# A change to a kernel

A Trainium2 kernel in Tile. Each change is traced through the code before it is run; then its result is given, and at the end why.

## The kernel

This version passes the check below.

~~~python
from contextlib import ExitStack
import concourse.bass as bass
import concourse.tile as tile
from concourse import mybir
from concourse.masks import make_identity
from concourse._compat import with_exitstack
F32 = mybir.dt.float32
I32 = mybir.dt.int32
AF = mybir.ActivationFunctionType
ALU = mybir.AluOpType
AX = mybir.AxisListType
PSUM = bass.MemoryType.PSUM
DRAM = bass.MemoryType.DRAM
P = 128
EPS = 1e-5
HEADS = 4
FFN_ITERS = 30
G = 4
WIN = 32
WIN2 = 160
ABREAST = 5
APART = 5
ROWS = 16
@with_exitstack
def gps_layer(
    ctx: ExitStack,
    tc: tile.TileContext,
    x: bass.AP,
    src: bass.AP,
    dst: bass.AP,
    edge_weight: bass.AP,
    gnn_weight: bass.AP,
    wq: bass.AP,
    wk: bass.AP,
    wv: bass.AP,
    wo: bass.AP,
    bo: bass.AP,
    ln_k_g: bass.AP,
    ln_k_b: bass.AP,
    ln_v_g: bass.AP,
    ln_v_b: bass.AP,
    ffn_ln_w: bass.AP,
    ffn_ln_b: bass.AP,
    ffn_W: bass.AP,
    ffn_b: bass.AP,
    out: bass.AP,
):
    nc = tc.nc
    N, C = x.shape
    E = src.shape[0]
    KC = C // P
    D = C // HEADS
    NT = -(-N // P)
    TAIL = N - (NT - 1) * P
    groups = [(t0, min(G, NT - t0)) for t0 in range(0, NT, G)]
    const = ctx.enter_context(tc.tile_pool(name="const", bufs=1))
    big = ctx.enter_context(tc.tile_pool(name="big", bufs=1))
    dram = ctx.enter_context(tc.tile_pool(name="dram", bufs=1, space=DRAM))
    p_a = ctx.enter_context(tc.tile_pool(name="p_a", bufs=1, space=PSUM))
    p_t = ctx.enter_context(tc.tile_pool(name="p_t", bufs=2, space=PSUM))
    lists = ctx.enter_context(tc.tile_pool(name="lists", bufs=1))
    ge = ctx.enter_context(tc.tile_pool(name="gnn2", bufs=2))
    gx = ctx.enter_context(tc.tile_pool(name="gnnx", bufs=ROWS))
    early = ExitStack()
    first = early.enter_context(tc.tile_pool(name="first", bufs=1))
    def rows_io(ap, tl, t0, nt, load, eng):
        full = nt if (t0 + nt) * P <= N else nt - 1
        parts = []
        if full:
            parts.append((tl[:, :full, :], ap[t0 * P : (t0 + full) * P, :].rearrange("(g p) c -> p g c", p=P)))
        if full < nt:
            parts.append((tl[:TAIL, full, :], ap[(t0 + full) * P : N, :]))
        for s, d in parts:
            if load:
                eng.dma_start(out=s, in_=d)
            else:
                eng.dma_start(out=d, in_=s)
    def load_rows(ap, tl, t0, nt, eng):
        if (t0 + nt) * P > N:
            nc.vector.memset(tl[:, nt - 1, :], 0.0)
        rows_io(ap, tl, t0, nt, True, eng)
    ident = const.tile([P, P], F32, name="ident")
    make_identity(nc, ident)
    mhalf = const.tile([P, 8], F32, name="mhalf")
    nc.gpsimd.memset(mhalf, -0.5)
    def row_all(name, ap, width):
        t = first.tile([P, width], F32, name=name)
        nc.sync.dma_start(out=t, in_=ap.rearrange("(o c) -> o c", o=1).to_broadcast([P, width]))
        return t
    bo_r = row_all("bo_r", bo, C)
    lnw_r = row_all("lnw_r", ffn_ln_w, C)
    lnb_r = row_all("lnb_r", ffn_ln_b, C)
    lk = first.tile([D + 1, P // D, P], F32, name="lk")
    rv = first.tile([D + 1, D], F32, name="rv")
    gcol = first.tile([D, 2], F32, name="gcol")
    nc.vector.memset(lk, 0.0)
    for i, ap in enumerate((ln_k_g, ln_v_g)):
        nc.sync.dma_start(out=gcol[:, i : i + 1], in_=ap.rearrange("(p o) -> p o", o=1))
    for s in range(P // D):
        nc.vector.tensor_scalar(lk[:D, s, s * D : (s + 1) * D], ident[:D, :D], gcol[:, 0:1], None, ALU.mult)
        nc.sync.dma_start(out=lk[D : D + 1, s, s * D : (s + 1) * D], in_=ln_k_b.rearrange("(o c) -> o c", o=1))
    nc.vector.tensor_scalar(rv[:D, :], ident[:D, :D], gcol[:, 1:2], None, ALU.mult)
    nc.sync.dma_start(out=rv[D : D + 1, :], in_=ln_v_b.rearrange("(o c) -> o c", o=1))
    def rstd_of(pool, var, shape, scale, name):
        ve = pool.tile(shape, F32, name=name + "_ve")
        nc.vector.tensor_scalar(ve, var, scale, EPS, ALU.mult, ALU.add)
        rs = pool.tile(shape, F32, name=name + "_rs")
        nc.gpsimd.tensor_tensor(rs, ve, mhalf[:, : shape[1]], ALU.pow)
        return rs
    def ln_stats(pool, tl, nt, name):
        st = pool.tile([P, G, 6], F32, name=name + "_st")
        mv = pool.tile([P, G, 2], F32, name=name + "_mv")
        for j in range(nt):
            nc.vector.bn_stats(st[:, j, :], tl[:, j, :])
        for j in range(nt):
            nc.vector.bn_aggr(mv[:, j, :], st[:, j, :])
        return mv, rstd_of(pool, mv[:, :nt, 1], [P, nt], 1.0, name)
    wkv = first.tile([P, KC, 2 * C], F32, name="wkv")
    wg = const.tile([P, KC, C], F32, name="wg")
    nc.sync.dma_start(out=wg, in_=gnn_weight.rearrange("(k p) c -> p k c", p=P))
    wq_n = first.tile([P, KC, C], F32, name="wq_n")
    nc.sync.dma_start(out=wq_n, in_=wq.rearrange("(k p) c -> p k c", p=P))
    woT = first.tile([P, KC, C], F32, name="woT")
    w2 = const.tile([P, KC, C], F32, name="w2")
    with tc.tile_pool(name="prep", bufs=2) as prep:
        def transposed(dest, nat):
            for k in range(KC):
                pt = p_t.tile([P, C], F32, name="pt")
                for m in range(KC):
                    nc.tensor.transpose(pt[:, m * P : (m + 1) * P], nat[:, m, k * P : (k + 1) * P], ident)
                nc.vector.tensor_copy(dest[:, k, :], pt)
        for dest, ap in ((wkv[:, :, :C], wk), (wkv[:, :, C:], wv), (woT, wo)):
            nat = prep.tile([P, KC, C], F32, name="nat")
            nc.sync.dma_start(out=nat, in_=ap.rearrange("(k p) c -> p k c", p=P))
            if ap is not wo:
                cm = prep.tile([P, KC], F32, name="cm")
                nc.vector.tensor_reduce(cm, nat, AX.X, ALU.add)
                nc.vector.tensor_scalar(cm, cm, 1.0 / C, None, ALU.mult)
                nc.vector.tensor_tensor(nat, nat, cm[:, :, None].to_broadcast([P, KC, C]), ALU.subtract)
            transposed(dest, nat)
        wh = wkv.rearrange("p k (h d) -> p (k h) d", d=D)
        hm = prep.tile([P, KC * 2 * HEADS], F32, name="hm")
        nc.vector.tensor_reduce(hm, wh, AX.X, ALU.add)
        nc.vector.tensor_scalar(hm, hm, 1.0 / D, None, ALU.mult)
        nc.vector.tensor_tensor(wh, wh, hm[:, :, None].to_broadcast([P, KC * 2 * HEADS, D]), ALU.subtract)
        nat = prep.tile([P, KC, C], F32, name="nat")
        nc.sync.dma_start(out=nat, in_=ffn_W.rearrange("(k p) c -> p k c", p=P))
        b_c = prep.tile([P, KC], F32, name="b_c")
        for k in range(KC):
            nc.sync.dma_start(out=b_c[:, k : k + 1], in_=ffn_b[k * P : (k + 1) * P].rearrange("(p o) -> p o", o=1))
        wl = prep.tile([P, KC, C], F32, name="wl")
        nc.vector.tensor_tensor(wl, nat, lnb_r[:, None, :].to_broadcast([P, KC, C]), ALU.mult)
        wb = prep.tile([P, KC], F32, name="wb")
        nc.vector.tensor_reduce(wb, wl, AX.X, ALU.add)
        nc.vector.tensor_add(wb, wb, b_c)
        ws = prep.tile([P, KC, C], F32, name="ws")
        nc.vector.tensor_tensor(ws, nat, lnw_r[:, None, :].to_broadcast([P, KC, C]), ALU.mult)
        wm = prep.tile([P, KC], F32, name="wm")
        nc.vector.tensor_reduce(wm, ws, AX.X, ALU.add)
        nc.vector.tensor_sub(wm, wb, wm)
        nc.vector.tensor_scalar(wm, wm, 1.0 / C, None, ALU.mult)
        for k in range(KC):
            nc.vector.tensor_scalar(ws[:, k, :], ws[:, k, :], wm[:, k : k + 1], None, ALU.add)
        transposed(w2, ws)
    EC = E // P
    ER = E - EC * P
    NE = EC + (1 if ER else 0)
    Q = P // WIN
    NQ = -(-NE // Q)
    STEP = Q * P * N // E
    assert STEP * E == Q * P * N and STEP % 4 == 0
    OFF = STEP // 2 - WIN2 // 2
    def win(q):
        return min(max(q * STEP + OFF, 0), N - WIN2)
    src_i = lists.tile([P, NE], I32, name="src_i")
    dst_f = first.tile([P, NE], F32, name="dst_f")
    ew = lists.tile([P, NE], F32, name="ew")
    rel = lists.tile([P, NE], F32, name="rel")
    ewl = first.tile([P, NE], F32, name="ewl")
    relq = lists.tile([P, NQ], F32, name="relq")
    flag_i = first.tile([1, 1], I32, name="flag_i")
    iota_f = lists.tile([P, WIN2], F32, name="iota_f")
    nc.gpsimd.iota(iota_f, pattern=[[1, WIN2]], base=0, channel_multiplier=0, allow_small_or_imprecise_dtypes=True)
    with tc.tile_pool(name="eprep", bufs=2) as ep:
        tq = ep.tile([P, P // Q], F32, name="tq", bufs=1)
        nc.gpsimd.iota(
            tq, pattern=[[-Q, P // Q]], base=0, channel_multiplier=1, allow_small_or_imprecise_dtypes=True
        )
        mq0 = ep.tile([P, P // Q], F32, name="mq0", bufs=1)
        nc.vector.tensor_scalar(mq0, tq, -0.5, None, ALU.is_gt)
        mq = ep.tile([P, P // Q], F32, name="mq", bufs=1)
        nc.vector.scalar_tensor_tensor(mq, tq, float(Q) - 0.5, mq0, op0=ALU.is_lt, op1=ALU.mult)
        tj = ep.tile([P, P // Q], F32, name="tj", bufs=1)
        nc.vector.tensor_tensor(tj, tq, mq, ALU.mult)
        jt = ep.tile([P, 1], F32, name="jt", bufs=1)
        nc.vector.tensor_reduce(jt, tj, AX.X, ALU.add)
        wt = ep.tile([P, P], F32, name="wt", bufs=1)
        for j in range(Q):
            nc.vector.tensor_scalar(
                wt[:, j * WIN : (j + 1) * WIN], jt.to_broadcast([P, WIN]), float(j), None, ALU.is_equal
            )
        wcol = ep.tile([P, 1], F32, name="wcol", bufs=1)
        for j in range(Q):
            nc.gpsimd.iota(
                wcol[j * WIN : (j + 1) * WIN], pattern=[[0, 1]], base=0, channel_multiplier=1,
                allow_small_or_imprecise_dtypes=True,
            )
        w0q = ep.tile([P, NQ], F32, name="w0q", bufs=1)
        nc.gpsimd.iota(w0q, pattern=[[STEP, NQ]], base=OFF, channel_multiplier=0, allow_small_or_imprecise_dtypes=True)
        nc.vector.tensor_scalar(w0q, w0q, 0.0, float(N - WIN2), ALU.max, ALU.min)
        for dest, ap, dt in ((src_i, src, I32), (dst_f, dst, I32), (ew, edge_weight, F32)):
            for t0 in range(0, NE, P):
                full = min(P, EC - t0)
                cols = min(P, NE - t0)
                nat = ep.tile([P, P], dt, name="nat" if dt == F32 else "nat_i")
                if cols > full:
                    nc.gpsimd.memset(nat, 0)
                    nc.sync.dma_start(out=nat[full:cols, :ER], in_=ap[EC * P :].rearrange("(o e) -> o e", o=1))
                nc.sync.dma_start(
                    out=nat[:full, :], in_=ap[t0 * P : (t0 + full) * P].rearrange("(t p) -> t p", p=P)
                )
                if dt != F32:
                    nf = ep.tile([P, P], F32, name="nat")
                    nc.vector.tensor_copy(nf[:cols], nat[:cols])
                    nat = nf
                pe = p_t.tile([P, P], F32, name="pt")
                nc.tensor.transpose(pe[:, :cols], nat[:cols, :], ident[:cols, :cols])
                nc.vector.tensor_copy(dest[:, t0 : t0 + cols], pe[:, :cols])
                if dest is dst_f:
                    nr = ep.tile([P, P], F32, name="nr")
                    nc.vector.tensor_scalar(nr[:cols], nat[:cols], nat[:cols, 0:1], None, ALU.subtract)
                    pr = p_t.tile([P, P], F32, name="pt")
                    nc.tensor.transpose(pr[:, :cols], nr[:cols, :], ident[:cols, :cols])
                    nc.vector.tensor_copy(rel[:, t0 : t0 + cols], pr[:, :cols])
                    nq = -(-cols // Q)
                    bq = ep.tile([P, P // Q], F32, name="bq")
                    nc.vector.tensor_scalar(bq[:cols, :nq], mq[:cols, :nq], nat[:cols, 0:1], None, ALU.mult)
                    pq = p_t.tile([P, P // Q], F32, name="pt")
                    nc.tensor.matmul(pq[:, :nq], lhsT=wt[:cols, :], rhs=bq[:cols, :nq], start=True, stop=True)
                    nc.vector.scalar_tensor_tensor(
                        relq[:, t0 // Q : t0 // Q + nq], pq[:, :nq], wcol, w0q[:, t0 // Q : t0 // Q + nq],
                        op0=ALU.add, op1=ALU.subtract,
                    )
        w0 = ep.tile([P, NQ * Q], F32, name="w0", bufs=1)
        nc.vector.tensor_copy(w0.rearrange("p (q j) -> p q j", j=Q), w0q[:, :, None].to_broadcast([P, NQ, Q]))
        w0 = w0[:, :NE]
        nc.vector.tensor_sub(w0, dst_f, w0)
        outs = ep.tile([P, NE], F32, name="outs", bufs=1)
        outs2 = ep.tile([P, NE], F32, name="outs2", bufs=1)
        nc.vector.tensor_scalar(outs, rel, 0.0, None, ALU.is_lt)
        nc.vector.scalar_tensor_tensor(outs2, rel, float(WIN) - 0.5, outs, op0=ALU.is_gt, op1=ALU.add)
        nc.vector.scalar_tensor_tensor(outs, w0, -0.5, outs2, op0=ALU.is_lt, op1=ALU.add)
        nc.vector.scalar_tensor_tensor(outs2, w0, float(WIN2) - 0.5, outs, op0=ALU.is_gt, op1=ALU.add)
        nc.vector.tensor_scalar(outs, outs2, 1.0, None, ALU.min)
        if ER:
            nc.gpsimd.affine_select(
                outs[:, EC:], outs[:, EC:], pattern=[[0, 1]], compare_op=ALU.is_ge, fill=0.0, base=ER - 1,
                channel_multiplier=-1,
            )
        nc.vector.tensor_tensor(ewl, ew, outs, ALU.mult)
        cnt1 = ep.tile([P, 1], F32, name="cnt1", bufs=1)
        nc.vector.tensor_reduce(cnt1, outs, AX.X, ALU.add)
        ones = ep.tile([P, 1], F32, name="ones", bufs=1)
        nc.vector.memset(ones, 1.0)
        pcnt = p_t.tile([1, 1], F32, name="pt")
        nc.tensor.matmul(pcnt, lhsT=cnt1, rhs=ones, start=True, stop=True)
        nc.vector.tensor_copy(flag_i, pcnt)
    xnd = dram.tile([N, C], F32, name="xnd")
    acc = dram.tile([N + P, C], F32, name="acc")
    accw = dram.tile([NT * P, C], F32, name="accw")
    def zeroed(rows, pool, eng):
        z = pool.tile([P, 1024], F32, name="z", bufs=1)
        nc.vector.memset(z, 0.0)
        flat = rows.rearrange("n c -> (n c)").rearrange("(p f) -> p f", p=P)
        for o in range(0, flat.shape[1], 1024):
            n = min(1024, flat.shape[1] - o)
            eng.dma_start(out=flat[:, o : o + n], in_=z[:, :n])
    xnT = [big.tile([P, nt, KC, P], F32, name=f"big{i}") for i, (t0, nt) in enumerate(groups)]
    mix = const.tile([P, KC, C], F32, name="mix")
    with ExitStack() as ph:
        w2p = ph.enter_context(tc.tile_pool(name="w1", bufs=2))
        for gi, (t0, nt) in enumerate(groups):
            xt = w2p.tile([P, G, C], F32, name="xt")
            load_rows(x, xt, t0, nt, nc.sync)
            mv, rs = ln_stats(w2p, xt, nt, "x")
            xng = w2p.tile([P, G, C], F32, name="xng")
            for j in range(nt):
                nc.vector.tensor_scalar(
                    xng[:, j, :], xt[:, j, :], mv[:, j, 0:1], rs[:, j : j + 1], ALU.subtract, ALU.mult
                )
            rows_io(xnd, xng, t0, nt, False, nc.scalar)
            for j0 in range(0, nt, 2):
                n = min(2, nt - j0)
                pt = p_t.tile([P, 2, KC, P], F32, name="pt")
                for j in range(n):
                    for k in range(KC):
                        nc.tensor.transpose(pt[:, j, k, :], xng[:, j0 + j, k * P : (k + 1) * P], ident)
                nc.scalar.activation(xnT[gi][:, j0 : j0 + n], pt[:, :n], AF.Copy, bias=1.0)
        zeroed(accw, w2p, nc.sync)
    n_out = nc.values_load(flag_i[0:1, 0:1], min_val=0, max_val=E)
    with tc.If(n_out > 0):
        with ExitStack() as pg_:
            gp = pg_.enter_context(tc.tile_pool(name="gnn", bufs=2))
            p_g = pg_.enter_context(tc.tile_pool(name="p_g", bufs=2, space=PSUM))
            zeroed(acc, gp, nc.sync)
            rowno = gp.tile([P, 1], F32, name="rowno", bufs=1)
            nc.gpsimd.iota(
                rowno, pattern=[[0, 1]], base=N, channel_multiplier=1, allow_small_or_imprecise_dtypes=True
            )
            jp = gp.tile([P, P], I32, name="jp", bufs=1)
            nc.gpsimd.iota(jp, pattern=[[1, P]], base=0, channel_multiplier=-1)
            below = gp.tile([P, P], F32, name="below", bufs=1)
            nc.vector.tensor_scalar(below, jp, 0.0, None, ALU.is_lt)
            for t in range(NE):
                rows = P if t < EC else ER
                xg = gp.tile([P, C], F32, name="xg")
                nc.gpsimd.indirect_dma_start(
                    out=xg[:rows], out_offset=None, in_=xnd,
                    in_offset=bass.IndirectOffsetOnAxis(ap=src_i[:rows, t : t + 1], axis=0),
                )
                d = dst_f[:rows, t : t + 1]
                pb = p_t.tile([P, P], F32, name="pt")
                nc.tensor.transpose(pb[:, :rows], d.to_broadcast([rows, P]), ident[:rows, :rows])
                junk = gp.tile([P, P], F32, name="junk")
                cnt = gp.tile([P, 1], F32, name="cnt")
                nc.vector.scalar_tensor_tensor(
                    junk[:rows, :rows], pb[:rows, :rows], d, below[:rows, :rows], op0=ALU.is_equal,
                    op1=ALU.mult, accum_out=cnt[:rows],
                )
                sel = gp.tile([P, P], F32, name="sel")
                nc.vector.tensor_scalar(
                    sel[:rows, :rows], pb[:rows, :rows], d, ewl[:rows, t : t + 1], ALU.is_equal, ALU.mult
                )
                move = gp.tile([P, 1], F32, name="move")
                nc.vector.tensor_sub(move[:rows], rowno[:rows], d)
                nc.vector.scalar_tensor_tensor(
                    move[:rows], cnt[:rows], 0.5, move[:rows], op0=ALU.is_gt, op1=ALU.mult
                )
                idx = gp.tile([P, 1], I32, name="idx")
                nc.vector.tensor_tensor(idx[:rows], move[:rows], d, ALU.add)
                pg = p_g.tile([P, C], F32, name="pg")
                nc.tensor.matmul(pg[:rows], lhsT=sel[:rows, :rows], rhs=xg[:rows], start=True, stop=True)
                ms = gp.tile([P, C], F32, name="ms")
                nc.scalar.copy(ms[:rows], pg[:rows])
                nc.gpsimd.indirect_dma_start(
                    out=acc, out_offset=bass.IndirectOffsetOnAxis(ap=idx[:rows, 0:1], axis=0),
                    in_=ms[:rows], in_offset=None, compute_op=ALU.add,
                )
            for gi, (t0, nt) in enumerate(groups):
                ac = gp.tile([P, G, C], F32, name="ac", bufs=1)
                load_rows(acc, ac, t0, nt, nc.sync)
                for j in range(nt):
                    pt = p_t.tile([P, KC, P], F32, name="pt")
                    for k in range(KC):
                        nc.tensor.transpose(pt[:, k, :], ac[:, j, k * P : (k + 1) * P], ident)
                    aT = gp.tile([P, KC, P], F32, name="aT")
                    nc.scalar.copy(aT, pt)
                    pg = p_g.tile([P, C], F32, name="pg")
                    for k in range(KC):
                        nc.tensor.matmul(
                            pg, lhsT=aT[:, k, :], rhs=wg[:, k, :], start=(k == 0), stop=(k == KC - 1)
                        )
                    nc.vector.tensor_copy(ac[:, j, :], pg)
                rows_io(accw, ac, t0, nt, False, nc.sync)
    SLOTS = 4
    pa = p_a.tile([P, KC, SLOTS * P], F32, name="pa")
    nc.vector.memset(pa, 0.0)
    last_of = [max(q for q in range(NQ) if win(q) < (j + 1) * P and win(q) + WIN2 > j * P) for j in range(NT)]
    class Edges:
        gathered = 0
        summed = 0
        added = 0
        freed = 0
        xg, sel, pq, sq, aT = {}, {}, {}, {}, {}
    ed = Edges()
    def gathers(n):
        while n and ed.gathered < min(NE, ed.summed * Q + ROWS):
            t = ed.gathered
            ed.xg[t] = gx.tile([P, C], F32, name="xg")
            nc.gpsimd.indirect_dma_start(
                out=ed.xg[t], out_offset=None, in_=xnd,
                in_offset=bass.IndirectOffsetOnAxis(ap=src_i[:, t : t + 1], axis=0),
            )
            ed.gathered += 1
            n -= 1
    def selections(q):
        t0, nt = q * Q, min(Q, NE - q * Q)
        se = ge.tile([P, Q, WIN], F32, name="se", bufs=1)
        nc.vector.tensor_tensor(
            se[:, :nt, :], rel[:, t0 : t0 + nt, None].to_broadcast([P, nt, WIN]),
            iota_f[:, None, :WIN].to_broadcast([P, nt, WIN]), ALU.is_equal,
        )
        sel = ge.tile([P, Q, WIN], F32, name="sel", bufs=3)
        nc.vector.tensor_tensor(
            sel[:, :nt, :], se[:, :nt, :], ew[:, t0 : t0 + nt, None].to_broadcast([P, nt, WIN]), ALU.mult
        )
        selq = ge.tile([P, WIN2], F32, name="selq", bufs=3)
        nc.vector.tensor_tensor(
            selq, relq[:, q : q + 1].to_broadcast([P, WIN2]), iota_f, ALU.is_equal
        )
        ed.sel[q] = (sel, selq)
    def sum_quad():
        q = ed.summed
        nt = min(Q, NE - q * Q)
        pq = p_t.tile([P, C], F32, name="pt")
        for j in range(nt):
            nc.tensor.matmul(
                pq[j * WIN : (j + 1) * WIN, :], lhsT=ed.sel[q][0][:, j, :], rhs=ed.xg.pop(q * Q + j),
                start=True, stop=True, tile_position=(0, j * WIN),
            )
        ed.pq[q] = pq
        ed.summed += 1
    def copy_quads():
        for q in sorted(ed.pq):
            rows = min(Q, NE - q * Q) * WIN
            sq = ge.tile([P, C], F32, name="sq")
            nc.scalar.copy(sq[:rows], ed.pq.pop(q)[:rows])
            ed.sq[q] = (rows, sq)
    def add_quads():
        for q in sorted(ed.sq):
            rows, sq = ed.sq.pop(q)
            _, selq = ed.sel.pop(q)
            n0, n1 = win(q), win(q) + WIN2
            cuts = [n0] + [c for c in range(0, NT * P, SLOTS * P) if n0 < c < n1] + [n1]
            for lo, hi in zip(cuts, cuts[1:]):
                c = lo % (SLOTS * P)
                for k in range(KC):
                    nc.tensor.matmul(
                        pa[:, k, c : c + hi - lo], lhsT=sq[:rows, k * P : (k + 1) * P],
                        rhs=selq[:rows, lo - n0 : hi - n0], start=False, stop=(q == NQ - 1), skip_group_check=True,
                    )
            ed.added += 1
    def free_nodes():
        while ed.freed < NT and last_of[ed.freed] < ed.added:
            j = ed.freed
            gi = j // G
            if gi not in ed.aT:
                ed.aT[gi] = ge.tile([P, KC, G * P], F32, name="aT", bufs=3)
            c, d = (j % SLOTS) * P, (j % G) * P
            nc.scalar.copy(ed.aT[gi][:, :, d : d + P], pa[:, :, c : c + P])
            nc.vector.memset(pa[:, :, c : c + P], 0.0)
            ed.freed += 1
    ctx.enter_context(tc.manual_schedule())
    with ExitStack() as ph:
        w1p = ph.enter_context(tc.tile_pool(name="w1b", bufs=1))
        w3p = ph.enter_context(tc.tile_pool(name="w1s", bufs=3))
        p_kv = ph.enter_context(tc.tile_pool(name="p_kv", bufs=3, space=PSUM))
        p_acc = ph.enter_context(tc.tile_pool(name="p_acc", bufs=1, space=PSUM))
        eps_t = w1p.tile([P, 1], F32, name="eps_t")
        nc.vector.memset(eps_t, EPS)
        kns = [w1p.tile([P, 2 * HEADS, D + 1], F32, name=f"kn{i}") for i in range(3)]
        for kn in kns:
            nc.vector.memset(kn[:, :, D:], 1.0)
        pacc = p_acc.tile([D + 1, HEADS, D + 1], F32, name="pacc")
        def kv_product(t):
            kn = kns[t % 3]
            rows = TAIL if t == NT - 1 else P
            for h in range(HEADS):
                nc.tensor.matmul(
                    pacc[:, h, :], lhsT=kn[:rows, h, :], rhs=kn[:rows, HEADS + h, :],
                    start=(t == 0 and h == 0), stop=(t == NT - 1 and h == HEADS - 1), skip_group_check=True,
                )
        gathers(ROWS)
        for t in range(NT + 2):
            copy_quads()
            free_nodes()
            if t < NT:
                gi, j = t // G, t % G
                pkv = p_kv.tile([P, 2 * HEADS, D], F32, name="pkv")
                for k in range(KC):
                    nc.tensor.matmul(
                        pkv.rearrange("p h d -> p (h d)"), lhsT=xnT[gi][:, j, k, :], rhs=wkv[:, k, :],
                        start=(k == 0), stop=(k == KC - 1),
                    )
                sq = w3p.tile([P, 2 * HEADS, D], F32, name="sq")
                nc.scalar.activation(sq, pkv, AF.Square)
                v8 = w3p.tile([P, 2 * HEADS], F32, name="v8")
                nc.vector.tensor_reduce(v8, sq, AX.X, ALU.add)
                sd8 = w3p.tile([P, 2 * HEADS], F32, name="sd8")
                nc.scalar.activation(sd8, v8, AF.Sqrt, bias=eps_t, scale=1.0 / D)
            if t % 2 == 1:
                selections(ed.summed)
            if t < NT:
                rs8 = w3p.tile([P, 2 * HEADS], F32, name="rs8")
                nc.vector.reciprocal(rs8, sd8)
                nc.vector.tensor_tensor(
                    kns[t % 3][:, :, :D], pkv, rs8[:, :, None].to_broadcast([P, 2 * HEADS, D]), ALU.mult
                )
            if t >= 2:
                kv_product(t - 2)
            add_quads()
            if t % 2 == 1:
                sum_quad()
                gathers(Q)
        psum_kv = w1p.tile([D + 1, HEADS, D + 1], F32, name="psum_kv")
        nc.vector.tensor_copy(psum_kv, pacc)
        bd = w1p.tile([P, KC, P], F32, name="bd")
        nc.vector.memset(bd, 0.0)
        for h in range(KC):
            pbd = p_kv.tile([P, P], F32, name="pkv")
            for s in range(P // D):
                r = slice(s * D, (s + 1) * D)
                hd = h * (P // D) + s
                py = p_kv.tile([D + 1, P], F32, name="pkv")
                nc.tensor.matmul(py, lhsT=psum_kv[:, hd, :], rhs=lk[:, s, :], start=True, stop=True)
                y = w3p.tile([D + 1, P], F32, name="y")
                nc.vector.tensor_copy(y, py)
                nc.tensor.matmul(pbd[:, r], lhsT=y, rhs=rv, start=True, stop=True)
                nc.vector.tensor_scalar(bd[r, h, r], pbd[r, r], 1.0 / N, None, ALU.mult)
        at = w1p.tile([P, KC, C], F32, name="at")
        am = w1p.tile([P, KC], F32, name="am")
        for h in range(KC):
            pm = p_kv.tile([P, C], F32, name="pkv")
            nc.tensor.matmul(pm, lhsT=bd[:, h, :], rhs=wq_n[:, h, :], start=True, stop=True)
            nc.vector.tensor_copy(at[:, h, :], pm)
        nc.vector.tensor_reduce(am, at, AX.X, ALU.add)
        nc.vector.tensor_scalar(am, am, 1.0 / C, None, ALU.mult)
        nc.vector.tensor_tensor(at, at, am[:, :, None].to_broadcast([P, KC, C]), ALU.subtract)
        for m in range(KC):
            pm = p_kv.tile([P, C], F32, name="pkv")
            for h in range(KC):
                nc.tensor.matmul(
                    pm, lhsT=at[:, h, m * P : (m + 1) * P], rhs=woT[:, h, :], start=(h == 0), stop=(h == KC - 1)
                )
            nc.vector.scalar_tensor_tensor(mix[:, m, :], bo_r, 1.0 / C, pm, op0=ALU.mult, op1=ALU.add)
    early.close()
    base = [b.rearrange("p g k n -> p g (k n)") for b in xnT]
    def plan():
        T_PASS, T_MATRIX, T_QUAD, T_GATHER, T_POW, T_CHAIN = 4.7, 3.7, 2.0, 1.3, 1.2, 14.0
        now, pool = 0.0, 0.0
        quads, got, started = ed.summed, ed.gathered, []
        whole, based = [], {}
        active, mixed, steps, k = {}, 0, [], 0
        landed = {}
        summed, passes = 0, 0
        while len(based) < len(groups) or active or len(started) < len(groups):
            item, nq, cost, start = None, 0, 0.0, None
            while summed < len(groups) and quads > last_of[min((summed + 1) * G, NT) - 1]:
                whole.append(summed)
                summed += 1
            ready = [g for g, (last, it, at) in active.items() if last + APART <= k and at <= now + 1.0]
            if mixed < min(len(groups), summed + 1):
                item, cost = ("mix", mixed), T_MATRIX
                mixed += 1
            elif whole:
                item, cost = ("W", whole.pop(0)), T_MATRIX
                based[item[1]] = k
            elif ready:
                if len(started) < len(groups):
                    g = min(ready, key=lambda g: (active[g][0], g))
                else:
                    g = min(ready, key=lambda g: (active[g][1], active[g][0]))
                it = active[g][1]
                passes += 1
                item, cost = ("pass", g, it), T_PASS
                if it == FFN_ITERS - 1:
                    del active[g]
                else:
                    active[g] = (k, it + 1, now + T_CHAIN)
                pool = max(pool, now) + T_POW
            if len(active) < ABREAST and len(started) in based and based[len(started)] + 3 <= k:
                start = len(started)
                started.append(start)
                active[start] = (k, 0, now + 8.0)
            ahead = G * P / STEP * (ABREAST + 1.2 + passes / FFN_ITERS)
            while quads < min(NQ, ahead) and nq < (1 if item else 2):
                while got < min(NE, quads * Q + ROWS):
                    pool = max(pool, now - 6.0) + T_GATHER
                    landed[got] = pool + 2.0
                    got += 1
                if max(landed.get(t, 0.0) for t in range(quads * Q, min(NE, (quads + 1) * Q))) > now + cost:
                    break
                quads += 1
                nq += 1
                cost += T_QUAD
            steps.append((item, nq, start))
            now += max(cost, 1.0)
            k += 1
        return steps
    ph = ctx
    hp = ph.enter_context(tc.tile_pool(name="ffh", bufs=ABREAST))
    fp = ph.enter_context(tc.tile_pool(name="ffw", bufs=2))
    p_o = ph.enter_context(tc.tile_pool(name="pf_o", bufs=2, space=PSUM))
    norm, zs, zTs, pos, xts, first_norm = {}, {}, {}, {}, {}, {}
    def flat(h, nt):
        return h[:, : nt // 2].rearrange("p q c j -> p (q c j)")
    def act1(gi, h):
        nt = groups[gi][1]
        s = hp.tile([P, G // 2, C, 2], F32, name="s")
        nc.scalar.activation(flat(s, nt), flat(h, nt), AF.Tanh)
        return s
    def act2(gi, h, s):
        nt = groups[gi][1]
        sf = flat(s, nt)
        nc.vector.scalar_tensor_tensor(sf, sf, 0.01, flat(h, nt), op0=ALU.mult, op1=ALU.add)
        nc.scalar.activation(sf, sf, AF.Silu)
    def stats(gi, s):
        t0, nt = groups[gi]
        st = hp.tile([P, G // 2, 6], F32, name="st")
        for q in range(nt // 2):
            nc.vector.bn_stats(st[:, q, :], s[:, q].rearrange("p c j -> p (c j)"))
        sv = st.rearrange("p q (j f) -> p (q j) f", f=3)
        ve = fp.tile([P, G], F32, name="ve")
        nc.gpsimd.tensor_scalar(ve[:, :nt], sv[:, :nt, 2], 1.0 / C, EPS, ALU.mult, ALU.add)
        rs = hp.tile([P, G], F32, name="rs")
        nc.gpsimd.tensor_tensor(rs[:, :nt], ve[:, :nt], mhalf[:, :nt], ALU.pow)
        norm[gi] = (s, sv, rs)
    def normed(gi):
        t0, nt = groups[gi]
        s, sv, rs = norm.pop(gi)
        z = fp.tile([P, G, C], F32, name="z", bufs=3)
        for j in range(nt):
            nc.vector.tensor_scalar(
                z[:, j, :], s[:, j // 2, :, j % 2], sv[:, j, 1:2], rs[:, j : j + 1], ALU.subtract, ALU.mult
            )
        zs[gi] = z
    def transposes(gi):
        t0, nt = groups[gi]
        z = zs.pop(gi)
        zT = fp.tile([P, G, KC, P], F32, name="zT")
        pts = []
        for q in range(nt // 2):
            pt = p_t.tile([P, 2, KC, P], F32, name="pt")
            for i in range(2):
                for k in range(KC):
                    nc.tensor.transpose(pt[:, i, k, :], z[:, 2 * q + i, k * P : (k + 1) * P], ident)
            pts.append(pt)
        zTs[gi] = (zT, pts)
    def copies(gi):
        zT, pts = zTs[gi]
        for q, pt in enumerate(pts):
            nc.scalar.activation(zT[:, 2 * q : 2 * q + 2], pt, AF.Copy, bias=1.0)
    def matrix(nt, lhsT, rhs, paired=False):
        po = p_o.tile([P, G // 2, C, 2] if paired else [P, G, C], F32, name="po")
        for j in range(nt):
            for k in range(KC):
                nc.tensor.matmul(
                    po[:, j // 2, :, j % 2] if paired else po[:, j, :], lhsT=lhsT(j, k), rhs=rhs[:, k, :],
                    start=(k == 0 and (j % 2 == 0 or not paired)), stop=(k == KC - 1), skip_group_check=paired,
                )
        return po
    steps = plan()
    K = len(steps)
    item = lambda k: steps[k][0] if 0 <= k < K and steps[k][0] else (None, None)
    fresh = None
    for k in range(K + 3):
        nq = steps[k][1] if k < K else 0
        copy_quads()
        free_nodes()
        for q in range(ed.summed, ed.summed + nq):
            selections(q)
        kind, gi = item(k)[:2]
        if kind in ("mix", "W"):
            t0, nt = groups[gi]
            xts[kind, gi] = fp.tile([P, G, C], F32, name="xt")
            load_rows(x if kind == "mix" else accw, xts[kind, gi], t0, nt, nc.sync)
        if kind == "pass":
            transposes(gi)
        kind1, g1 = item(k - 1)[:2]
        if kind1 == "pass":
            zT, _ = zTs.pop(g1)
            pos[g1] = matrix(groups[g1][1], lambda j, k: zT[:, j, k, :], w2, True)
        elif kind1 == "mix":
            pos[g1] = matrix(groups[g1][1], lambda j, k: xnT[g1][:, j, k, :], mix)
        elif kind1 == "W":
            aT = ed.aT.pop(g1)
            pos[g1] = matrix(groups[g1][1], lambda j, k: aT[:, k, j * P : (j + 1) * P], wg)
        add_quads()
        for _ in range(nq):
            sum_quad()
        gathers(2)
        kind2, g2 = item(k - 2)[:2]
        last = kind2 == "pass" and item(k - 2)[2] == FFN_ITERS - 1
        if kind2 == "pass" and not last:
            s2 = act1(g2, pos[g2])
        if kind == "pass":
            copies(gi)
        if kind2 == "pass" and not last:
            act2(g2, pos.pop(g2), s2)
        elif last:
            t0, nt = groups[g2]
            o = fp.tile([P, G, C], F32, name="z", bufs=3)
            for q in range(nt // 2):
                h = pos[g2][:, q].rearrange("p c j -> p j c")
                r = slice(2 * q, 2 * q + 2)
                nc.vector.tensor_tensor(o[:, r, :], h, base[g2][:, r, :], ALU.add)
            pos.pop(g2)
            rows_io(out, o, t0, nt, False, nc.sync)
        elif kind2 == "mix":
            nt = groups[g2][1]
            nc.vector.tensor_tensor(base[g2], pos.pop(g2)[:, :nt, :], xts.pop((kind2, g2))[:, :nt, :], ALU.add)
        elif kind2 == "W":
            nt = groups[g2][1]
            ac = xts.pop((kind2, g2))[:, :nt, :]
            nc.vector.tensor_tensor(ac, pos.pop(g2)[:, :nt, :], ac, ALU.add)
            nc.vector.scalar_tensor_tensor(base[g2], ac, 0.0, base[g2], op0=ALU.max, op1=ALU.add)
        kind3, g3 = item(k + 2)[:2]
        if kind3 == "pass":
            normed(g3)
        if kind2 == "pass" and not last:
            stats(g2, s2)
        start = steps[k][2] if k < K else None
        if start is not None:
            first_norm[start] = ln_stats(fp, base[start], groups[start][1], "f")
        if fresh is not None:
            nt = groups[fresh][1]
            mv, rs = first_norm.pop(fresh)
            h = fp.tile([P, G // 2, C, 2], F32, name="z", bufs=3)
            for j in range(nt):
                nc.vector.tensor_scalar(
                    h[:, j // 2, :, j % 2], base[fresh][:, j, :], mv[:, j, 0:1], rs[:, j : j + 1], ALU.subtract, ALU.mult
                )
            s3 = act1(fresh, h)
            act2(fresh, h, s3)
            stats(fresh, s3)
        fresh = start
        gathers(Q)
_INS = [
    "x", "src", "dst", "edge_weight", "L0_gnn_weight", "L0_mix_wq", "L0_mix_wk", "L0_mix_wv", "L0_mix_wo", "L0_mix_bo",
    "L0_mix_ln_k_g", "L0_mix_ln_k_b", "L0_mix_ln_v_g", "L0_mix_ln_v_b", "L0_ffn_ln_w", "L0_ffn_ln_b", "L0_ffn_W",
    "L0_ffn_b",
]
_OUTS = [((12500, 256), "float32")]
def kernel(**inputs):
    import numpy as _np
    import concourse.bacc as _bacc
    import concourse.tile as _tile
    from concourse import mybir as _mybir
    from concourse.bass_utils import run_bass_kernel_spmd as _run
    nc = _bacc.Bacc("TRN2", target_bir_lowering=False, num_devices=1)
    arrays, args = {}, []
    for name in _INS:
        a = _np.ascontiguousarray(inputs[name])
        arrays[f"in_{name}_dram"] = a
        args.append(nc.dram_tensor(f"in_{name}_dram", a.shape, _mybir.dt.from_np(a.dtype), kind="ExternalInput").ap())
    for i, (shape, dtype) in enumerate(_OUTS):
        dt = _mybir.dt.from_np(_np.dtype(dtype))
        args.append(nc.dram_tensor(f"out_{i}_dram", shape, dt, kind="ExternalOutput").ap())
    with _tile.TileContext(nc) as tc:
        gps_layer(tc, *args)
    r = _run(nc, [arrays], core_ids=[0])
    return r.results[0]["out_0_dram"]
~~~

## The check

Each version is built for the chip and then run in the instruction-level simulator with its race detector on. The run must end, and the outputs must be finite and agree with the reference within bounds. A version can fail by a data race, a semaphore race, a deadlock, NaN or inf, wrong values, a read of memory that it has not written, or a refusal by the build. The simulator fills memory that was never written with NaN and refuses most reads of bytes that still belong to an earlier tile. Tile gives a tile its slot at its first write; tiles of one tag take their slots in the order in which the code first writes them, while other ready work may be reordered; a deadlock over slots is found when the kernel is built. The race detector takes semaphore waits and drains, with what follows from them, as order. Queue order serves between TensorE's matmuls and transposes, except in the row-tile case below; on another engine it does not order a compute instruction's write after an earlier compute instruction's read, whatever the distance. It also counts as data races, when nothing orders them, two engines on one PSUM bank and 32-partition quadrant, reads included; two matmuls from different row tiles of one tiling mode into one bank and quadrant; and two Pool instructions in which different Q7 cores both read or both write the same 16 partitions, the cores being counted from each operand's start partition. A wait on an engine's compute instruction covers its earlier compute instructions. Most reads of SBUF or PSUM bytes last written under another tensor's name are refused, padding included.

## Change 1, to the kernel above

~~~diff
--- before.py
+++ after.py
@@ -16,11 +16,11 @@
 HEADS = 4
 FFN_ITERS = 30
 G = 4
-WIN = 32
-WIN2 = 160
+WIN = 16
+WIN2 = 192
 ABREAST = 5
 APART = 5
-ROWS = 16
+ROWS = 20
 @with_exitstack
 def gps_layer(
     ctx: ExitStack,
@@ -166,6 +166,8 @@
     ER = E - EC * P
     NE = EC + (1 if ER else 0)
     Q = P // WIN
+    STRIP = 32
+    PER = STRIP // WIN
     NQ = -(-NE // Q)
     STEP = Q * P * N // E
     assert STEP * E == Q * P * N and STEP % 4 == 0
@@ -199,12 +201,14 @@
             nc.vector.tensor_scalar(
                 wt[:, j * WIN : (j + 1) * WIN], jt.to_broadcast([P, WIN]), float(j), None, ALU.is_equal
             )
+        wrow = ep.tile([P, Q, WIN], F32, name="wrow", bufs=1)
+        nc.gpsimd.iota(
+            wrow, pattern=[[0, Q], [1, WIN]], base=0, channel_multiplier=0, allow_small_or_imprecise_dtypes=True
+        )
+        pw = p_t.tile([P, P], F32, name="pt")
+        nc.tensor.transpose(pw, wrow.rearrange("p j w -> p (j w)"), ident)
         wcol = ep.tile([P, 1], F32, name="wcol", bufs=1)
-        for j in range(Q):
-            nc.gpsimd.iota(
-                wcol[j * WIN : (j + 1) * WIN], pattern=[[0, 1]], base=0, channel_multiplier=1,
-                allow_small_or_imprecise_dtypes=True,
-            )
+        nc.vector.tensor_copy(wcol, pw[:, 0:1])
         w0q = ep.tile([P, NQ], F32, name="w0q", bufs=1)
         nc.gpsimd.iota(w0q, pattern=[[STEP, NQ]], base=OFF, channel_multiplier=0, allow_small_or_imprecise_dtypes=True)
         nc.vector.tensor_scalar(w0q, w0q, 0.0, float(N - WIN2), ALU.max, ALU.min)
@@ -246,7 +250,7 @@
         w0 = w0[:, :NE]
         nc.vector.tensor_sub(w0, dst_f, w0)
         outs = ep.tile([P, NE], F32, name="outs", bufs=1)
-        outs2 = ep.tile([P, NE], F32, name="outs2", bufs=1)
+        outs2 = ewl
         nc.vector.tensor_scalar(outs, rel, 0.0, None, ALU.is_lt)
         nc.vector.scalar_tensor_tensor(outs2, rel, float(WIN) - 0.5, outs, op0=ALU.is_gt, op1=ALU.add)
         nc.vector.scalar_tensor_tensor(outs, w0, -0.5, outs2, op0=ALU.is_lt, op1=ALU.add)
@@ -257,6 +261,9 @@
                 outs[:, EC:], outs[:, EC:], pattern=[[0, 1]], compare_op=ALU.is_ge, fill=0.0, base=ER - 1,
                 channel_multiplier=-1,
             )
+        nc.vector.scalar_tensor_tensor(rel, outs, -1024.0, rel, op0=ALU.mult, op1=ALU.add)
+        for u in range(1, PER):
+            nc.vector.tensor_scalar(rel[:, u::PER], rel[:, u::PER], float(u * WIN), None, ALU.add)
         nc.vector.tensor_tensor(ewl, ew, outs, ALU.mult)
         cnt1 = ep.tile([P, 1], F32, name="cnt1", bufs=1)
         nc.vector.tensor_reduce(cnt1, outs, AX.X, ALU.add)
@@ -269,11 +276,11 @@
     acc = dram.tile([N + P, C], F32, name="acc")
     accw = dram.tile([NT * P, C], F32, name="accw")
     def zeroed(rows, pool, eng):
-        z = pool.tile([P, 1024], F32, name="z", bufs=1)
+        z = pool.tile([P, 512], F32, name="z", bufs=1)
         nc.vector.memset(z, 0.0)
         flat = rows.rearrange("n c -> (n c)").rearrange("(p f) -> p f", p=P)
-        for o in range(0, flat.shape[1], 1024):
-            n = min(1024, flat.shape[1] - o)
+        for o in range(0, flat.shape[1], 512):
+            n = min(512, flat.shape[1] - o)
             eng.dma_start(out=flat[:, o : o + n], in_=z[:, :n])
     xnT = [big.tile([P, nt, KC, P], F32, name=f"big{i}") for i, (t0, nt) in enumerate(groups)]
     mix = const.tile([P, KC, C], F32, name="mix")
@@ -385,38 +392,40 @@
             n -= 1
     def selections(q):
         t0, nt = q * Q, min(Q, NE - q * Q)
-        se = ge.tile([P, Q, WIN], F32, name="se", bufs=1)
+        se = ge.tile([P, Q, STRIP], F32, name="se", bufs=1)
         nc.vector.tensor_tensor(
-            se[:, :nt, :], rel[:, t0 : t0 + nt, None].to_broadcast([P, nt, WIN]),
-            iota_f[:, None, :WIN].to_broadcast([P, nt, WIN]), ALU.is_equal,
+            se[:, :nt, :], rel[:, t0 : t0 + nt, None].to_broadcast([P, nt, STRIP]),
+            iota_f[:, None, :STRIP].to_broadcast([P, nt, STRIP]), ALU.is_equal,
         )
-        sel = ge.tile([P, Q, WIN], F32, name="sel", bufs=3)
+        sel = ge.tile([P, Q, STRIP], F32, name="sel", bufs=2)
         nc.vector.tensor_tensor(
-            sel[:, :nt, :], se[:, :nt, :], ew[:, t0 : t0 + nt, None].to_broadcast([P, nt, WIN]), ALU.mult
+            sel[:, :nt, :], se[:, :nt, :], ew[:, t0 : t0 + nt, None].to_broadcast([P, nt, STRIP]), ALU.mult
         )
-        selq = ge.tile([P, WIN2], F32, name="selq", bufs=3)
+        selq = ge.tile([P, WIN2], F32, name="selq", bufs=2)
         nc.vector.tensor_tensor(
             selq, relq[:, q : q + 1].to_broadcast([P, WIN2]), iota_f, ALU.is_equal
         )
         ed.sel[q] = (sel, selq)
-    def sum_quad():
+    def sum_octet():
         q = ed.summed
         nt = min(Q, NE - q * Q)
         pq = p_t.tile([P, C], F32, name="pt")
-        for j in range(nt):
-            nc.tensor.matmul(
-                pq[j * WIN : (j + 1) * WIN, :], lhsT=ed.sel[q][0][:, j, :], rhs=ed.xg.pop(q * Q + j),
-                start=True, stop=True, tile_position=(0, j * WIN),
-            )
+        for u in range(PER):
+            for j in range(u, nt, PER):
+                r = j // PER * STRIP
+                nc.tensor.matmul(
+                    pq[r : r + STRIP, :], lhsT=ed.sel[q][0][:, j, :], rhs=ed.xg.pop(q * Q + j),
+                    start=(u == 0), stop=(u == PER - 1 or j + 1 == nt), tile_position=(0, r),
+                )
         ed.pq[q] = pq
         ed.summed += 1
-    def copy_quads():
+    def copy_octets():
         for q in sorted(ed.pq):
-            rows = min(Q, NE - q * Q) * WIN
+            rows = -(-min(Q, NE - q * Q) // PER) * STRIP
             sq = ge.tile([P, C], F32, name="sq")
             nc.scalar.copy(sq[:rows], ed.pq.pop(q)[:rows])
             ed.sq[q] = (rows, sq)
-    def add_quads():
+    def add_octets():
         for q in sorted(ed.sq):
             rows, sq = ed.sq.pop(q)
             _, selq = ed.sel.pop(q)
@@ -462,7 +471,7 @@
                 )
         gathers(ROWS)
         for t in range(NT + 2):
-            copy_quads()
+            copy_octets()
             free_nodes()
             if t < NT:
                 gi, j = t // G, t % G
@@ -478,7 +487,7 @@
                 nc.vector.tensor_reduce(v8, sq, AX.X, ALU.add)
                 sd8 = w3p.tile([P, 2 * HEADS], F32, name="sd8")
                 nc.scalar.activation(sd8, v8, AF.Sqrt, bias=eps_t, scale=1.0 / D)
-            if t % 2 == 1:
+            if t % 4 == 3:
                 selections(ed.summed)
             if t < NT:
                 rs8 = w3p.tile([P, 2 * HEADS], F32, name="rs8")
@@ -488,10 +497,10 @@
                 )
             if t >= 2:
                 kv_product(t - 2)
-            add_quads()
-            if t % 2 == 1:
-                sum_quad()
-                gathers(Q)
+            add_octets()
+            if t % 4 == 3:
+                sum_octet()
+            gathers(2)
         psum_kv = w1p.tile([D + 1, HEADS, D + 1], F32, name="psum_kv")
         nc.vector.tensor_copy(psum_kv, pacc)
         bd = w1p.tile([P, KC, P], F32, name="bd")
@@ -526,25 +535,25 @@
     early.close()
     base = [b.rearrange("p g k n -> p g (k n)") for b in xnT]
     def plan():
-        T_PASS, T_MATRIX, T_QUAD, T_GATHER, T_POW, T_CHAIN = 4.7, 3.7, 2.0, 1.3, 1.2, 14.0
+        T_PASS, T_MATRIX, T_OCTET, T_GATHER, T_POW, T_CHAIN = 4.7, 3.7, 2.1, 1.3, 1.2, 14.0
         now, pool = 0.0, 0.0
-        quads, got, started = ed.summed, ed.gathered, []
+        octets, got, started = ed.summed, ed.gathered, []
         whole, based = [], {}
         active, mixed, steps, k = {}, 0, [], 0
         landed = {}
         summed, passes = 0, 0
         while len(based) < len(groups) or active or len(started) < len(groups):
             item, nq, cost, start = None, 0, 0.0, None
-            while summed < len(groups) and quads > last_of[min((summed + 1) * G, NT) - 1]:
+            while summed < len(groups) and octets > last_of[min((summed + 1) * G, NT) - 1]:
                 whole.append(summed)
                 summed += 1
             ready = [g for g, (last, it, at) in active.items() if last + APART <= k and at <= now + 1.0]
-            if mixed < min(len(groups), summed + 1):
+            if whole and mixed > whole[0]:
+                item, cost = ("W", whole.pop(0)), T_MATRIX
+                based[item[1]] = k
+            elif mixed < min(len(groups), summed + 1):
                 item, cost = ("mix", mixed), T_MATRIX
                 mixed += 1
-            elif whole:
-                item, cost = ("W", whole.pop(0)), T_MATRIX
-                based[item[1]] = k
             elif ready:
                 if len(started) < len(groups):
                     g = min(ready, key=lambda g: (active[g][0], g))
@@ -563,16 +572,16 @@
                 started.append(start)
                 active[start] = (k, 0, now + 8.0)
             ahead = G * P / STEP * (ABREAST + 1.2 + passes / FFN_ITERS)
-            while quads < min(NQ, ahead) and nq < (1 if item else 2):
-                while got < min(NE, quads * Q + ROWS):
+            while octets < min(NQ, ahead) and nq < 1:
+                while got < min(NE, octets * Q + ROWS):
                     pool = max(pool, now - 6.0) + T_GATHER
                     landed[got] = pool + 2.0
                     got += 1
-                if max(landed.get(t, 0.0) for t in range(quads * Q, min(NE, (quads + 1) * Q))) > now + cost:
+                if max(landed.get(t, 0.0) for t in range(octets * Q, min(NE, (octets + 1) * Q))) > now + cost:
                     break
-                quads += 1
+                octets += 1
                 nq += 1
-                cost += T_QUAD
+                cost += T_OCTET
             steps.append((item, nq, start))
             now += max(cost, 1.0)
             k += 1
@@ -645,54 +654,66 @@
     fresh = None
     for k in range(K + 3):
         nq = steps[k][1] if k < K else 0
-        copy_quads()
+        copy_octets()
         free_nodes()
         for q in range(ed.summed, ed.summed + nq):
             selections(q)
         kind, gi = item(k)[:2]
         if kind in ("mix", "W"):
             t0, nt = groups[gi]
-            xts[kind, gi] = fp.tile([P, G, C], F32, name="xt")
-            load_rows(x if kind == "mix" else accw, xts[kind, gi], t0, nt, nc.sync)
+            xts[kind, gi] = fp.tile([P, G, C], F32, name="xt", bufs=1)
+            if kind == "mix":
+                rows_io(x, xts[kind, gi], t0, nt, True, nc.sync)
+            else:
+                nc.sync.dma_start(
+                    out=xts[kind, gi][:, :nt, :],
+                    in_=accw[t0 * P : (t0 + nt) * P, :].rearrange("(g p) c -> p g c", p=P),
+                )
         if kind == "pass":
             transposes(gi)
         kind1, g1 = item(k - 1)[:2]
         if kind1 == "pass":
             zT, _ = zTs.pop(g1)
-            pos[g1] = matrix(groups[g1][1], lambda j, k: zT[:, j, k, :], w2, True)
+            pos[kind1, g1] = matrix(groups[g1][1], lambda j, k: zT[:, j, k, :], w2, True)
         elif kind1 == "mix":
-            pos[g1] = matrix(groups[g1][1], lambda j, k: xnT[g1][:, j, k, :], mix)
+            pos[kind1, g1] = matrix(groups[g1][1], lambda j, k: xnT[g1][:, j, k, :], mix)
         elif kind1 == "W":
             aT = ed.aT.pop(g1)
-            pos[g1] = matrix(groups[g1][1], lambda j, k: aT[:, k, j * P : (j + 1) * P], wg)
-        add_quads()
+            pos[kind1, g1] = matrix(groups[g1][1], lambda j, k: aT[:, k, j * P : (j + 1) * P], wg)
+        add_octets()
         for _ in range(nq):
-            sum_quad()
+            sum_octet()
         gathers(2)
         kind2, g2 = item(k - 2)[:2]
         last = kind2 == "pass" and item(k - 2)[2] == FFN_ITERS - 1
         if kind2 == "pass" and not last:
-            s2 = act1(g2, pos[g2])
+            s2 = act1(g2, pos[kind2, g2])
         if kind == "pass":
             copies(gi)
         if kind2 == "pass" and not last:
-            act2(g2, pos.pop(g2), s2)
+            act2(g2, pos.pop((kind2, g2)), s2)
         elif last:
             t0, nt = groups[g2]
             o = fp.tile([P, G, C], F32, name="z", bufs=3)
             for q in range(nt // 2):
-                h = pos[g2][:, q].rearrange("p c j -> p j c")
+                h = pos[kind2, g2][:, q].rearrange("p c j -> p j c")
                 r = slice(2 * q, 2 * q + 2)
                 nc.vector.tensor_tensor(o[:, r, :], h, base[g2][:, r, :], ALU.add)
-            pos.pop(g2)
+            pos.pop((kind2, g2))
             rows_io(out, o, t0, nt, False, nc.sync)
         elif kind2 == "mix":
             nt = groups[g2][1]
-            nc.vector.tensor_tensor(base[g2], pos.pop(g2)[:, :nt, :], xts.pop((kind2, g2))[:, :nt, :], ALU.add)
+            po, xt = pos.pop((kind2, g2)), xts.pop((kind2, g2))
+            full = nt if (groups[g2][0] + nt) * P <= N else nt - 1
+            nc.vector.tensor_tensor(base[g2][:, :full, :], po[:, :full, :], xt[:, :full, :], ALU.add)
+            if full < nt:
+                nc.vector.tensor_tensor(
+                    base[g2][:TAIL, full, :], po[:TAIL, full, :], xt[:TAIL, full, :], ALU.add
+                )
         elif kind2 == "W":
             nt = groups[g2][1]
             ac = xts.pop((kind2, g2))[:, :nt, :]
-            nc.vector.tensor_tensor(ac, pos.pop(g2)[:, :nt, :], ac, ALU.add)
+            nc.vector.tensor_tensor(ac, pos.pop((kind2, g2))[:, :nt, :], ac, ALU.add)
             nc.vector.scalar_tensor_tensor(base[g2], ac, 0.0, base[g2], op0=ALU.max, op1=ALU.add)
         kind3, g3 = item(k + 2)[:2]
         if kind3 == "pass":
~~~

### Trace

1. Hunks in order.
 - Constants: WIN 32→16, WIN2 160→192, ROWS 16→20 (gx slots).
 - STRIP=32 and PER=2 are new, and Q becomes 8.
 - `wcol` now comes from a `wrow` iota, a PE transpose into tag `pt`, and a VectorE copy.
 - `outs2 = ewl` replaces a tile.
 - `rel` is shifted by -1024·outs, and odd columns by +16.
 - `zeroed` uses 512 columns.
 - `se`/`sel`/`selq` have new shapes and bufs=2.
 - `sum_octet` makes two accumulating matmuls per 32-row strip.
 - The first loop sums every fourth trip.
 - `plan` has a new W/mix priority and one octet per step.
 - `xt` has bufs=1, the tail memset is gone, and W loads `accw` in one DMA.
 - `pos` is keyed by (kind, group).

2. Sizes. N=12500 gives NT=98, TAIL=84 and 25 groups, the last with nt=2. E is not printed. E=200000 fits the SBUF budget of step 8 and gives NE=1563 (EC=1562, ER=64), NQ=196, STEP=8·128·12500/200000=64 and OFF=32-96=-64. The old STEP was 32 with OFF -64, so the margin around each octet stays 64 nodes.

3. `wcol`. `wrow[i, j, w] = w`, so after the transpose `pw[p, 0] = p % 16`, which is the row within a window. The old slices, which with WIN=16 would start at 16·j, are gone. PSUM is read by VectorE only, and `pw` is 512 bytes of one bank. `tq = p - 8q`, so `jt = p % 8` and `wt[p, 16j+w]` selects chunk j. In the last block cols=27 and nq=4, which fills relq 192..195. All columns are written.

4. `rel`. Are strips shared without mixing? An even chunk with rel 0..15 hits strip columns 0..15, and an odd chunk is shifted to 16..31. Row 32·(j//2)+rel equals 16j+w, which is relq's layout. An even chunk with rel 16..31 would hit its neighbour, but `outs` is 1 there and -1024 removes it. Rel within 1024..1055 would re-enter, which needs a 128-edge chunk spanning over a thousand nodes; with destinations in order and about 8 nodes per chunk this does not arise, although the input order is not printed. Padding has ew=0. The branch reads `dst_f` and `ewl`, not `rel`. Removed edges go through `ewl`, so each counts once.

5. `outs2 = ewl`. It is first written from `rel`, then read, rewritten, read into `outs`, and overwritten by `ew*outs`. No earlier value of ewl is needed, and Tile's dependencies order these.

6. `sum_octet`. For nt=8: u=0 runs j=0,2,4,6 with start=True into rows 0, 32, 64, 96, then u=1 runs j=1,3,5,7 with start=False. Does a start in strip 32 clear strip 0's bits? The Trainium skill's PSUM page states that the zero region is the bank times the quadrants written, and that groups in different quadrants of one bank are independent. Each strip is exactly one quadrant, so the second matmul adds to its own partial sum. All use K=128 and row tile 0, so queue order serves. For the last octet nt=3: j=0 start, j=2 start and stop, j=1 adds and stops; rows=64 are all written. A builder check that looked at banks alone could object to four open groups; the lines do not show one.

7. Ring and slots.
 - First loop: sums occur at t=3,7,…,99, 25 octets. Gathered starts at 20, becomes 22 at t=3, 28 at t=6, and octet 1 at t=7 needs 16. At t=99 it is 214.
 - Main loop: k=0 sums octet 25 (chunks to 207), then gathers 10 to 224; k=1 needs 216. A gather of chunk t comes only after chunk t-20 has been summed, so a slot comes free for it.
 - `selq` of q is read one step after `selections(q)`, once q+1 is written; q-1 was read the step before, so two slots suffice.
 - `pa`: last_of[j]=2j+2 up to j=95 and 195 for the last two, and a 192-wide window touches at most three of four tiles. Earlier tiles are freed before the add.
 - `aT`: group 3 is first needed when added≥27, at k=3. W for group 0 is item k=1, with its matmuls at k=2, before that.

8. Space in bytes, padded to 32.
 - Persistent: lists 20384, const 6688, big 100352, ge 18944, gx 20480; 166848.
 - `first` 25152, giving 192000.
 - eprep about 17952 → 209952. w1 18816 → 210816. w1b with w1s 18400 → 210400.
 - Main: hp 20960, fp 25024 → 212832 of about 208 KiB. The old main sum is 162752+50080=212832, the same figure: four KiB of xt paid for the added rows.
 PSUM tags keep their banks.

9. `plan`. At k=0 octets=25, whole=[0,1,2], mixed=0, so mix 0; k=1 W 0; k=2 mix 1; k=3 W 1. Mix always precedes W of its group. At step k+2 W's matmuls store `pos` before mix's is popped, and the kind key keeps them apart. Base is written by mix at k+2 and by W at k+3. `ahead` starts at 8·6.2=49.6, enough for six groups, and grows 8 per finished group; no stall.

10. `xt` with one slot. W's DMA at k+1 waits for the VectorE read at k+2. Does that read wait on the sync queue? It needs mix's matmuls of k+1 and mix's earlier load. An output DMA may queue behind W's load, but a W directly after a mix comes only among items 0 to 5, before any output; a mix directly after a W also comes later, and an output DMA may queue behind its load, a case not traced here. Likely no cycle. The old code already made a third `pt` before its releasing `copies`.

11. Tail. Mix loads rows 0..83 of tile 97 and adds only those, so unloaded xt bytes are never read. Rows 84..127 of base keep xnT values, which are written and finite. W's single DMA covers accw rows 12288..12543; accw has 12544 rows, all zeroed (25088 = 49·512 columns). Normalisation works per partition row and only TAIL rows go out.

12. Forecast. The riskiest new access is the interleaved accumulation in one bank; it closes on one quadrant per strip with `tile_position=(0, r)`. The single `xt` slot closes on the read not needing the sync queue. What remains is a possible builder objection to open groups, and the tight space. A pass is expected.

Verdict before the run: it passes the check (chance of passing: 77 in 100).

### Result

The version passed the check.

## Why change 1 passed

A near version deadlocked:

~~~text
DeadlockException: Deadlock detected!
Tile xt_41705 (needed by I-41706, InstDMACopy from kernel.py::75) is waiting for a slot of tag 'xt' (without tag= or offset=, a tile's tag is its name) of pool 'ffw' (bufs=1); all of that tag's slots are held by xt_41635.
Tile aT_41770 (needed by I-41771, InstTensorCopy from kernel.py::449) is waiting for a slot of tag 'aT' (without tag= or offset=, a tile's tag is its name) of pool 'gnn2' (bufs=3); all of that tag's slots are held by aT_38986, aT_39919, aT_40852.
[cut]
~~~

From that version to this one:

~~~diff
--- before.py
+++ after.py
@@ -549,10 +549,10 @@
                 summed += 1
             ready = [g for g, (last, it, at) in active.items() if last + APART <= k and at <= now + 1.0]
-            if mixed < min(len(groups), summed + 1):
+            if whole and mixed > whole[0]:
+                item, cost = ("W", whole.pop(0)), T_MATRIX
+                based[item[1]] = k
+            elif mixed < min(len(groups), summed + 1):
                 item, cost = ("mix", mixed), T_MATRIX
                 mixed += 1
-            elif whole:
-                item, cost = ("W", whole.pop(0)), T_MATRIX
-                based[item[1]] = k
             elif ready:
                 if len(started) < len(groups):
@@ -573,5 +573,5 @@
                 active[start] = (k, 0, now + 8.0)
             ahead = G * P / STEP * (ABREAST + 1.2 + passes / FFN_ITERS)
-            while octets < min(NQ, ahead) and nq < (1 if item else 2):
+            while octets < min(NQ, ahead) and nq < 1:
                 while got < min(NE, octets * Q + ROWS):
                     pool = max(pool, now - 6.0) + T_GATHER
@@ -663,5 +663,11 @@
             t0, nt = groups[gi]
             xts[kind, gi] = fp.tile([P, G, C], F32, name="xt", bufs=1)
-            load_rows(x if kind == "mix" else accw, xts[kind, gi], t0, nt, nc.sync)
+            if kind == "mix":
+                rows_io(x, xts[kind, gi], t0, nt, True, nc.sync)
+            else:
+                nc.sync.dma_start(
+                    out=xts[kind, gi][:, :nt, :],
+                    in_=accw[t0 * P : (t0 + nt) * P, :].rearrange("(g p) c -> p g c", p=P),
+                )
         if kind == "pass":
             transposes(gi)
@@ -669,10 +675,10 @@
         if kind1 == "pass":
             zT, _ = zTs.pop(g1)
-            pos[g1] = matrix(groups[g1][1], lambda j, k: zT[:, j, k, :], w2, True)
+            pos[kind1, g1] = matrix(groups[g1][1], lambda j, k: zT[:, j, k, :], w2, True)
         elif kind1 == "mix":
-            pos[g1] = matrix(groups[g1][1], lambda j, k: xnT[g1][:, j, k, :], mix)
+            pos[kind1, g1] = matrix(groups[g1][1], lambda j, k: xnT[g1][:, j, k, :], mix)
         elif kind1 == "W":
             aT = ed.aT.pop(g1)
-            pos[g1] = matrix(groups[g1][1], lambda j, k: aT[:, k, j * P : (j + 1) * P], wg)
+            pos[kind1, g1] = matrix(groups[g1][1], lambda j, k: aT[:, k, j * P : (j + 1) * P], wg)
         add_octets()
         for _ in range(nq):
@@ -682,25 +688,31 @@
         last = kind2 == "pass" and item(k - 2)[2] == FFN_ITERS - 1
         if kind2 == "pass" and not last:
-            s2 = act1(g2, pos[g2])
+            s2 = act1(g2, pos[kind2, g2])
         if kind == "pass":
             copies(gi)
         if kind2 == "pass" and not last:
-            act2(g2, pos.pop(g2), s2)
+            act2(g2, pos.pop((kind2, g2)), s2)
         elif last:
             t0, nt = groups[g2]
             o = fp.tile([P, G, C], F32, name="z", bufs=3)
             for q in range(nt // 2):
-                h = pos[g2][:, q].rearrange("p c j -> p j c")
+                h = pos[kind2, g2][:, q].rearrange("p c j -> p j c")
                 r = slice(2 * q, 2 * q + 2)
                 nc.vector.tensor_tensor(o[:, r, :], h, base[g2][:, r, :], ALU.add)
-            pos.pop(g2)
+            pos.pop((kind2, g2))
             rows_io(out, o, t0, nt, False, nc.sync)
         elif kind2 == "mix":
             nt = groups[g2][1]
-            nc.vector.tensor_tensor(base[g2], pos.pop(g2)[:, :nt, :], xts.pop((kind2, g2))[:, :nt, :], ALU.add)
+            po, xt = pos.pop((kind2, g2)), xts.pop((kind2, g2))
+            full = nt if (groups[g2][0] + nt) * P <= N else nt - 1
+            nc.vector.tensor_tensor(base[g2][:, :full, :], po[:, :full, :], xt[:, :full, :], ALU.add)
+            if full < nt:
+                nc.vector.tensor_tensor(
+                    base[g2][:TAIL, full, :], po[:TAIL, full, :], xt[:TAIL, full, :], ALU.add
+                )
         elif kind2 == "W":
             nt = groups[g2][1]
             ac = xts.pop((kind2, g2))[:, :nt, :]
-            nc.vector.tensor_tensor(ac, pos.pop(g2)[:, :nt, :], ac, ALU.add)
+            nc.vector.tensor_tensor(ac, pos.pop((kind2, g2))[:, :nt, :], ac, ALU.add)
             nc.vector.scalar_tensor_tensor(base[g2], ac, 0.0, base[g2], op0=ALU.max, op1=ALU.add)
         kind3, g3 = item(k + 2)[:2]
~~~

The place most easily broken is the order of "W" items against the three `aT` slots and the single `xt` slot. A group's `aT` is released by its "W" matmuls, which stand one step after the item.

In the near version `plan` tests `mixed < min(len(groups), summed + 1)` first, so every permitted "mix" goes before any "W". With the trace's E, 25 octets are summed before the main loop, so groups 0 to 2 are whole, and steps 0 to 3 are all mixes with at most one octet each. Group 3's first copy stands at step 3, while "W" of group 0 is item 4 and its matmuls stand at step 5. The message shows the end: `aT_38986`, `aT_39919` and `aT_40852` hold all three slots, and `aT_41770` waits. `xt_41705` waits for `xt_41635`. By the code, its reader, a mix add on VectorE, likely stands behind the `pa` memset of `free_nodes`, which waits for the blocked `aT` copy.

Here `if whole and mixed > whole[0]:` serves "W" as soon as its group is mixed, so "W" of group 0 is item 1, and its matmuls at step 2 free an `aT` before a fourth is needed at step 3. `nq < 1` changes only steps without an item, and none comes before that point in the near version. Because "W" of a group may now directly follow its "mix", `pos[kind1, g1]` keeps the two products apart. The near version also runs `load_rows`, whose tail memset on VectorE writes the one-slot `xt`; this version drops it. Which edit alone suffices is not run.

On a chip. No chip run of this version is shown, and a pass in the simulator leaves that open.

The trace in hindsight. The forecast was right. Steps 7, 9 and 10 decided it: slot counts for `aT`, the W-first order, the `pos` key and the single `xt`. Step 1 is false on `se`, which keeps bufs=1; only `sel` and `selq` go to bufs=2. Step 9's "grows 8 per finished group" is loose rather than false: `passes / FFN_ITERS` is multiplied by 512/64 = 8, so `ahead` grows by 8 per 30 passes, whichever groups make them. Step 2 takes E=200000, which is not printed, so numbers in steps 2 to 4 and 6 to 10 rest on it. Step 4 rests on ordered destinations, unprinted too. The pass settles the doubt about four interleaved groups in one bank and the tight space sum for the build and simulator.

To carry over. When a planner's item order or a pool's `bufs` changes, count for each tag how many tiles are first written before the item that releases the oldest, and check that the releasing item cannot be put off by items that let more be written.
